# A change to a kernel

A Trainium2 kernel in raw Bass. Each change is traced through the code before it is run; then its result is given, and at the end why.

## The inputs

From the reference program:

~~~python
kernel_name = 'mk_xattn_ffn_d1_seqx_r4_3e3110'
~~~

The reference program's inputs, by name, type and shape:

~~~text
x: float32 [1, 2048, 256]
ctx_1024: float32 [1, 1601, 256]
L0_xattn_Wq: float32 [256, 256]
L0_xattn_bq: float32 [256]
L0_xattn_Wk: float32 [256, 256]
L0_xattn_bk: float32 [256]
L0_xattn_Wv: float32 [256, 256]
L0_xattn_bv: float32 [256]
L0_xattn_Wo: float32 [256, 256]
L0_xattn_bo: float32 [256]
L0_ffn_W_in: float32 [256, 1024]
L0_ffn_b_in: float32 [1024]
L0_ffn_W_out: float32 [1024, 256]
L0_ffn_b_out: float32 [256]
~~~

## The kernel

This version passes the check below. Parts that the changes do not touch are left out, as marked.

~~~python
import concourse.bass as bass
from concourse import mybir
from contextlib import ExitStack
import numpy as np
T = 2048
TC = 1601
D = 256
FF = 1024
NA, NB = 128, 16
NS, NG, NJ = 64, 16, 4
NM = 32
TOPK = int(2 * np.log(T))
AF = TC // NB
AP = 112
def shape_tables():
    a, b = np.arange(NA), np.arange(NB)
    F = np.zeros((NA, NS, 2))
    for s in range(NS):
        F[:, s, 0] = np.cos(2 * np.pi * ((s * a) % NA) / NA)
        F[:, s, 1] = -np.sin(2 * np.pi * ((s * a) % NA) / NA)
    F[:, 0, 1] = 1.0 - 2.0 * (a % 2)
    U = np.zeros((NS, NM, NB, 2))
    V = np.zeros((NS, NM, NB, 2))
# ... lines 24 to 44 left out
    P = V * (sign / D)[:, :, None, None]
    rows = [AF + 1 if x < TC - AF * NB else AF for x in range(NB)]
    ind = np.stack([F[0:rows[x]].sum(0) for x in range(NB)], 1)
    EK = np.zeros((2, NA, NS, 2))
# ... lines 49 to 53 left out
    def by_row(x):
        return x.reshape(NG, NJ, NM, 32).transpose(1, 2, 0, 3).reshape(128, -1)
    out = {
        "F": F.reshape(NA, 128),
        "IN1": np.tile(ind[:, 1].reshape(1, 128), (128, 1)),
        "IN0": np.tile(ind[:, 0].reshape(1, 128), (128, 1)),
        "IND": ind.reshape(NG, 128).T,
        "BO": np.concatenate([np.tile([float(NA), 0.0], NB), np.zeros(96)])[:, None],
# ... lines 62 to 65 left out
        "G": np.concatenate([np.tile(np.eye(NG), (NJ, 1)), np.zeros((64, NG))], 0),
# ... lines 67 to 82 left out
def build(nc, x, ctx_in, wqT, wkT, wvT, wo, winT, wout, cols, rows, tabf, tabi, tabr, turn, out, at):
    f32, bf16, f16 = mybir.dt.float32, mybir.dt.bfloat16, mybir.dt.float16
    ALU, ACT, AX = mybir.AluOpType, mybir.ActivationFunctionType, mybir.AxisListType
    MAGIC = 12582912.0
    YS = 2048.0
    TAKEN = -3.3e38
    NCONST = 384 + tabr.shape[1]
    es = ExitStack()
    with es:
        SL = 4096
        arena = es.enter_context(nc.sbuf_tensor("arena", [128, 9 * SL], f32))
        def slot(n, cols=SL, skip=0):
            return arena[:, n * SL + skip:n * SL + skip + cols]
# ... lines 96 to 99 left out
        BU = slot(4, 2048).rearrange("p (g c) -> p g c", g=NG)
        MIX = slot(4, 2048, 2048).rearrange("p (g c) -> p g c", g=NG)
# ... lines 102 to 105 left out
        H = arena[:, 1 * SL:5 * SL].rearrange("p (f t) -> p f t", f=8)
# ... lines 107 to 111 left out
        def sb(name, shape, dt=f32):
            return es.enter_context(nc.sbuf_tensor(name, shape, dt))
        tabs = sb("tabs", [128, NCONST])
        def tb(name, p=128):
            return tabs[0:p, at[name][0]:at[name][1]]
        def tb3(name):
            return tb(name).rearrange("p (g c) -> p g c", g=NG)
# ... lines 119 to 129 left out
        scr = sb("scr", [128, 4, 1024])
# ... lines 131 to 136 left out
        pr2 = scr[:, 1, 0:512].rearrange("p (g c) -> p g c", g=NG)
        own = scr[0:NS, 1, 512:1024]
        ins = sb("ins", [NS, 2, NM])
        wide = sb("wide", [128, 2, 512])
# ... lines 141 to 143 left out
        def small(n, p=128):
            sq[0] += n
            return sm[0:p, sq[0] - n:sq[0]]
# ... lines 147 to 153 left out
        mean, thr = m32[:, 16:32], small(2)
        negmx, zr, rz, eqrow, neq = (small(1) for _ in range(5))
        m16 = small(16, NB)
        v16, exv, eqv = small(16), small(16), small(16)
        cand = scr[0:NB, 2, 0:256]
        left = scr[0:NB, 2, 256:256 + 128]
        left2 = scr[:, 2, 512:512 + 256]
        r1, r2 = small(16), small(16)
        wx, wm, wom = small(8), small(8), small(8)
# ... lines 163 to 165 left out
        ysc, yrho, hsc, sc1, sc2 = small(1), small(1), small(1), small(8), small(1)
        a1, a2 = small(1, 1), small(1, 1)
        ones = sb("ones", [128, 128])
        inv = sb("inv", [1, 128])
        identb = sb("identb", [128, 128], f16)
        ps = es.enter_context(nc.psum_tensor("ps", [128, 8, 512], f32))
        def sem(name):
            return es.enter_context(nc.semaphore(name))
        names = ("ld_F ld_in ld_turn ld_wqk ld_tab ld_wv ld_win ld_wout ld_col ld_row "
                 "pe dve_link act_link pool_const ind_ready ind0_ready x2b_ready nz_ready "
                 "xh_a xh_d qt_ready wqk_ready qc_ready ucol_ready bb_ready cb_ready ss1_ready ss2_ready wini_ready win_ready woui_ready woutq_ready wvo_ready bvo_ready bvb_ready gram_a gram_d ab_ready own_ready "
                 "mean_ready shift_ready wide_zero cand_ready v16_ready ex_ready eq_ready zr_ready rz_ready pre_ready wn_ready "
                 "vh_ready mix_a mix_d os_a os_d tr_a x2_ready sd_ready "
                 "var_ready rs_ready y_a y_d yt_ready am_ready sc1_ready winq_a winq_d "
                 "wom_ready wg_ready gf_ready rf_ready yu_a yu_d yhi_p yrho_ready yq_ready h_ready hm_ready hsc_ready "
                 "yq_scale hi_p hi_a n_a n_d lo_d of_a o_d o_p o_last out_done ct_ready ones_ready pool_chain iv_a x2_p y_p xt_a identb_ready").split()
        S = {n: sem(n) for n in names}
        ld_ctx = [sem(f"ld_ctx{i}") for i in range(5)]
        ld_xs = [sem(f"ld_x{i}") for i in range(4)]
        order = []
        order += [("HT", 0)] + [("CD", i) for i in range(8)] + [("GG", 0), ("GG", 1), ("SM", 0)]
        order += [("KP", i) for i in range(4)] + [("XD", i) for i in range(4)] + [("KP", 4), ("KP", 5)]
        order += [("XD", i) for i in range(4, 8)] + [("CB", 0), ("WVO", 0), ("BVO", 0), ("KP", 6), ("KP", 7)]
        order += [("VP", i) for i in range(4)]
        order += [("GR", 0), ("GR", 1), ("WG1", 0), ("UU", 0), ("VP", 4), ("UU", 1), ("IN", 0), ("VP", 5), ("WG2", 0), ("IN", 1)]
        order += [("VP", 6), ("ME", 0), ("TM", 0), ("SH", 0), ("VP", 7), ("VP", 8), ("BC", 0)]
        order += [("VP", 9), ("VP", 10), ("EQ", 0), ("VP", 11), ("VP", 12), ("EE", 0), ("VP", 13), ("VP", 14), ("VP", 15)]
        order += [("OO", i) for i in range(8)] + [("WB", 0), ("WB", 1), ("TR", 0), ("TR", 1)]
        for i in range(6):
# ... lines 195 to 199 left out
        emptied = {
            "HT": lambda i: [],
            "CD": lambda i: [(S["ct_ready"], i + 1)],
            "GG": lambda i: [(S["wqk_ready"], i + 1), (S["qc_ready"], i + 1)],
            "SM": lambda i: [(S["ucol_ready"], 1)],
            "CB": lambda i: [(S["cb_ready"], 1)],
            "XD": lambda i: [(S["xt_a"], i + 1)],
            "KP": lambda i: [(S["qt_ready"], i + 1)],
            "GR": lambda i: [(S["gram_a"], i + 1), (S["gram_d"], i + 1)],
            "WVO": lambda i: [(S["wvo_ready"], 1)],
            "BVO": lambda i: [(S["bvo_ready"], 1)],
            "UU": lambda i: [(S["ab_ready"], i + 1)],
            "VP": lambda i: [(S["vh_ready"], i + 1 + (i > 0))],
            "IN": lambda i: [(S["own_ready"], i + 1)],
            "ME": lambda i: [(S["mean_ready"], 1)],
            "EE": lambda i: [(S["mix_a"], 1), (S["mix_d"], 1)],
            "SH": lambda i: [(S["shift_ready"], 1)],
            "WG1": lambda i: [(S["wg_ready"], 1)],
            "WG2": lambda i: [(S["gf_ready"], 1)],
            "WB": lambda i: [(S["winq_d" if i else "winq_a"], 1)],
            "TM": lambda i: [(S["cand_ready"], 1)],
            "BC": lambda i: [(S["v16_ready"], 1)],
            "EQ": lambda i: [(S["pre_ready"], 1)],
            "OO": lambda i: [(S["os_a" if i % 2 == 0 else "os_d"], i // 2 + 1)],
            "TR": lambda i: [(S["tr_a"], i + 1)],
            "IV": lambda i: [iv_emptied(i)],
            "TY": lambda i: [(S["yt_ready"], i + 1)],
            "AM": lambda i: [(S["yq_scale"], 1)],
            "M1": lambda i: [(S["h_ready"], i // 2 + 1 if i < 2 * PAIRS else i + 1 - PAIRS)],
            "HM": lambda i: [(S["hsc_ready"], 1)],
            "M2": lambda i: [stored(i)],
        }
        POOL_SUMS = (4, 6)
        def added(i):
            by_pool = sum(k <= i for k in POOL_SUMS)
            return (S["x2_p"], by_pool) if i in POOL_SUMS else (S["x2_ready"], i + 1 - by_pool)
        def iv_emptied(i):
            return (S["iv_a"], sum(k <= i for k in POOL_SUMS)) if i in POOL_SUMS else added(i)
        Y_BLOCKS = {"y_a": (0, 1, 4, 5, 8, 9, 12, 13), "y_p": (2, 3, 6, 7, 10, 11, 14, 15)}
        def y_done(*blocks):
            counts = [(k, sum(b <= max(blocks) for b in own)) for k, own in Y_BLOCKS.items() if set(own) & set(blocks)]
            return [(S[k], n) for k, n in counts]
        PAIRS = 13
        POOL_FINALS = (5,)
        ACT_HIGHS = (4, 7, 10, 13, 14, 15)
        POOL_HIGHS = tuple(n for n in range(16) if n not in ACT_HIGHS)
        STORES = (0, 1, 2, 3, 4, 6, 5)
        def piece(h, n):
            return h[:, n % 8, 1024 * (n // 8):1024 * (n // 8) + 1024]
        def low_piece(n):
            f, c = n % 8, n // 8
            return (Hlo5 if f < 4 else Hlo8)[:, f % 4, 1024 * c:1024 * c + 1024]
        def hidden_done(n):
            return n + 1 if n < PAIRS else 2 * n + 2 - PAIRS
        def high_done(n):
            by_act = sum(k <= n for k in ACT_HIGHS)
            return (S["hi_a"], by_act) if n in ACT_HIGHS else (S["hi_p"], n + 1 - by_act)
        def stored(i):
            by_pool = sum(k <= i for k in POOL_FINALS)
            return (S["o_p"], by_pool) if i in POOL_FINALS else (S["o_d"], i + 1 - by_pool)
        def bank(stage, i):
            return ps[:, nth[stage, i] % 8, :]
        def filled(eng, stage, i):
            eng.wait_ge(S["pe"], nth[stage, i] + 1)
        def take_bank(pe, stage, i):
            n = nth[stage, i]
            if n >= 8:
                prev, k = order[n - 8]
                for s, v in emptied[prev](k):
                    pe.wait_ge(s, v)
            return bank(stage, i)
        block = es.enter_context(nc.Block())
        @block.sync
        def _(sp):
            for i, (c0, n) in enumerate(((0, 512), (512, 512), (1024, 1024), (2048, 1024), (3072, 1024))):
                sp.dma_start(cx[0:AP, c0:c0 + n], ctx_in[AP * c0:AP * (c0 + n)].rearrange("(a c) -> a c", a=AP)).then_inc(ld_ctx[i], 16)
            sp.wait_ge(ld_ctx[2], 16)
            sp.dma_start(wqT_s.rearrange("p h n -> p (h n)"), wqT).then_inc(S["ld_wqk"], 16)
            sp.dma_start(wkT_s.rearrange("p h n -> p (h n)"), wkT).then_inc(S["ld_wqk"], 16)
            sp.wait_ge(ld_ctx[3], 16)
            for i in range(4):
                sp.dma_start(xs[:, 1024 * i:1024 * i + 1024], x[i]).then_inc(ld_xs[i], 16)
                if i == 1:
                    sp.dma_start(tabs[:, 128:384], tabi).then_inc(S["ld_in"], 16)
            sp.dma_start(wvT_s.rearrange("p h n -> p (h n)"), wvT).then_inc(S["ld_wv"], 16)
            sp.dma_start(wo_s.rearrange("p h n -> p (h n)"), wo).then_inc(S["ld_wv"], 16)
            sp.dma_start(tabs[:, 384:NCONST], tabr).then_inc(S["ld_tab"], 16)
            sp.dma_start(wraw[:, 0:2048], winT).then_inc(S["ld_win"], 16)
            sp.dma_start(wraw[:, 2048:4096], wout).then_inc(S["ld_wout"], 16)
            sp.dma_start(BU.rearrange("p g c -> p (g c)"), turn).then_inc(S["ld_turn"], 16)
            sp.dma_start(rowv[:], rows[0:1, :].to_broadcast([128, 2 * D])).then_inc(S["ld_row"], 16)
            for i in STORES:
                sp.wait_ge(*stored(i))
                sp.dma_start(out[i], xs[:, 512 * i:512 * i + 512]).then_inc(S["out_done"], 16)
            sp.wait_ge(S["o_last"], 1)
            sp.dma_start(out[7, :, 0:256], xs[:, 3584:3840]).then_inc(S["out_done"], 16)
            sp.wait_ge(S["out_done"], 9 * 16)
        def reciprocal_root(e, lo, hi, chain, first):
            r, n_, w = rs[:, lo:hi], nt[:, lo:hi], mv[:, lo:hi, 1]
            chain(first)
            chain(e.scalar_tensor_tensor(out=n_, in0=w, scalar=1e-5, in1=r, op0=ALU.add, op1=ALU.mult))
            chain(e.scalar_tensor_tensor(out=n_, in0=n_, scalar=-0.5, in1=r, op0=ALU.mult, op1=ALU.mult))
            chain(e.scalar_tensor_tensor(out=r, in0=n_, scalar=1.5, in1=r, op0=ALU.add, op1=ALU.mult))
            return e.scalar_tensor_tensor(out=nmr[:, lo:hi], in0=mv[:, lo:hi, 0], scalar=-1.0, in1=r,
                                          op0=ALU.mult, op1=ALU.mult)
        @block.gpsimd
        def _(pool):
            g = nc.gpsimd
            chained = [0]
            def chain(ins_):
                chained[0] += 1
                ins_.then_inc(S["pool_chain"], 1)
                pool.wait_ge(S["pool_chain"], chained[0])
            g.memset(ones[:], 1.0).then_inc(S["ones_ready"], 1)
            pool.wait_ge(S["ones_ready"], 1)
            g.memset(one, 1.0)
            g.memset(inv[:], 1.0 / 32767.0)
            g.memset(posM, MAGIC)
# ... lines 318 to 322 left out
            g.memset(wide[:], 0.0).then_inc(S["wide_zero"], 1)
            g.memset(MIX, 0.0).then_inc(S["nz_ready"], 1)
            pool.wait_ge(S["ld_in"], 16)
            i4 = indr[:].rearrange("p (s b r) -> p s b r", b=NB, r=2)
            g.tensor_copy(i4, tb("IN1").rearrange("p (s r) -> p s r", r=2).unsqueeze(2).to_broadcast([128, NS, NB, 2]))\
             .then_inc(S["ind0_ready"], 1)
            pool.wait_ge(S["ind0_ready"], 1)
            g.tensor_copy(i4[:, :, 0, :], tb("IN0").rearrange("p (s r) -> p s r", r=2)).then_inc(S["ind_ready"], 1)
            pool.wait_ge(S["ld_tab"], 16)
            g.tensor_copy(identb[:], tb("I")).then_inc(S["identb_ready"], 1)
            win3 = wraw[:, 0:2048].rearrange("p (f d) -> p f d", f=8)
            wou3 = wraw[:, 2048:4096].rearrange("p (f d) -> p f d", f=8)
            pool.wait_ge(S["ss1_ready"], 1)
            for f in range(8):
                ins_ = g.tensor_scalar(wint[:, f, :], win3[:, f, :], ss1[:, f:f + 1], 1.0, ALU.mult, ALU.mult)
            ins_.then_inc(S["wini_ready"], 1)
            pool.wait_ge(S["wini_ready"], 1)
            g.tensor_copy(winq_t, wint).then_inc(S["win_ready"], 1)
            pool.wait_ge(S["ss2_ready"], 1)
            pool.wait_ge(S["win_ready"], 1)
            for f in range(8):
                ins_ = g.tensor_scalar(wint[:, f, :], wou3[:, f, :], ss2[:, f:f + 1], 1.0, ALU.mult, ALU.mult)
            ins_.then_inc(S["woui_ready"], 1)
            pool.wait_ge(S["woui_ready"], 1)
            g.tensor_copy(woutq[:], wint).then_inc(S["woutq_ready"], 1)
            x3 = xs.rearrange("p (b d) -> p b d", b=NB)
            y3 = yn.rearrange("p (b d) -> p b d", b=NB)
            for n, i in enumerate(POOL_SUMS):
                pool.wait_ge(S["iv_a"], n + 1)
                g.tensor_tensor(xs[:, 512 * i:512 * i + 512], scr[:, n, 0:512], xs[:, 512 * i:512 * i + 512], ALU.add).then_inc(S["x2_p"], 1)
            def normalise(n):
                pool.wait_ge(S["rs_ready"], n + 3)
                for b in Y_BLOCKS["y_p"]:
                    if b // 8 == n:
                        g.tensor_scalar(y3[:, b, :], x3[:, b, :], rs[:, b:b + 1], nmr[:, b:b + 1], ALU.mult, ALU.add).then_inc(S["y_p"], 1)
            yt3 = qt.rearrange("p (h t) -> p h t", h=2)
            def y_high(c):
                pool.wait_ge(S["yt_ready"], 2 * c + 2)
                g.tensor_scalar(yhi[:, :, 512 * c:512 * c + 512], yt3[:, :, 512 * c:512 * c + 512], YS, 1.0, ALU.mult, ALU.mult)\
                 .then_inc(S["yhi_p"], 1)
            def high(n):
                pool.wait_ge(S["h_ready"], hidden_done(n))
                g.tensor_scalar(piece(Hhi, n), piece(H, n), gf[:, n % 8:n % 8 + 1], 1.0, ALU.mult, ALU.mult).then_inc(S["hi_p"], 1)
            def biased(q):
                qs = slice(4 * q, 4 * q + 4)
                g.tensor_tensor(x3[:, qs, :], x3[:, qs, :], rowv[:, D:2 * D].unsqueeze(1).to_broadcast([128, 4, D]), ALU.add)\
                 .then_inc(S["x2b_ready"], 1)
# ... lines 370 to 372 left out
            y_high(1)
            pool.wait_ge(S["yq_ready"], 3)
            y_high(2)
            y_high(3)
            pool.wait_ge(S["gf_ready"], 1)
            pool.wait_ge(S["ld_row"], 16)
            pool.wait_ge(S["yt_ready"], 8)
            for k, n in enumerate(POOL_HIGHS):
                if 1 <= k <= 4:
                    biased(k - 1)
                if k == 4:
                    pool.wait_ge(S["yu_a"], 4)
                    pool.wait_ge(S["yhi_p"], 4)
                high(n)
            def final(k):
                i = POOL_FINALS[k]
                pool.wait_ge(S["of_a"], k + 1)
                g.tensor_tensor(xs[:, 512 * i:512 * i + 512], fin[:, k, :], xs[:, 512 * i:512 * i + 512], ALU.add).then_inc(S["o_p"], 1)
            pool.wait_ge(S["x2b_ready"], 4)
            for k in range(len(POOL_FINALS)):
                final(k)
        def windows(w):
            return bass.AP(tensor=w.tensor, offset=w.offset + 1, ap=[list(w.ap[0]), [4, 4], [1, 4], [1, NB]])
        def wide_rows(part):
            return wide[:, part, :].rearrange("p (x l b r) -> p r x l b", x=4, l=4, r=2)[:, part]
        def kernel_rows(j, lag):
            return MIX[32 * j:32 * j + 32, :, 32 * j:32 * j + 32].rearrange("p g (x b r) -> p x g b r", x=4, r=2)[:, :, :, 3 - lag, :]
        def spectrum_rows(j, lag):
            o = bank("EE", 0)[32 * lag:32 * lag + 32, :]
            return o.rearrange("p (x g j r) -> p x g j r", x=4, g=NG, j=NJ)[:, :, :, j, :]
        def spectrum(h, q):
            return cx[:, h * 2048:(h + 1) * 2048].rearrange("p (b s r) -> p b s r", b=NB, r=2)[:, :, 16 * q:16 * q + 16]
        def spread(buf, h, bq):
            v = buf[:, h * 2048:(h + 1) * 2048].rearrange("p (s b r) -> p b s r", b=NB, r=2)
            return v[:, 4 * bq:4 * bq + 4]
        @block.scalar
        def _(act):
            a = nc.scalar
            linked = [0]
            def link(ins_):
                linked[0] += 1
                ins_.then_inc(S["act_link"], 1)
                act.wait_ge(S["act_link"], linked[0])
# ... lines 416 to 419 left out
            for i in range(8):
                filled(act, "CD", i)
                a.copy(spread(ct, i % 2, i // 2), bank("CD", i).rearrange("p (b s r) -> p b s r", b=4, r=2)).then_inc(S["ct_ready"], 1)
            x3 = xs.rearrange("p (b d) -> p b d", b=NB)
            xh3 = xh.rearrange("p (b d) -> p b d", b=NB)
            y3 = yn.rearrange("p (b d) -> p b d", b=NB)
            def normalise_x(k):
                act.wait_ge(S["var_ready"], k + 1)
                a.activation(sd[:, 8 * k:8 * k + 8], mv[:, 8 * k:8 * k + 8, 1], ACT.Sqrt, bias=eps).then_inc(S["sd_ready"], 1)
                act.wait_ge(S["rs_ready"], k + 1)
                for b in range(8 * k + 4, 8 * k + 8):
                    ins_ = a.activation(xh3[:, b, :], x3[:, b, :], ACT.Identity, bias=nmr[:, b:b + 1], scale=rs[:, b:b + 1])
                ins_.then_inc(S["xh_a"], 1)
            for h in range(2):
                filled(act, "GG", h)
                a.copy(wqk[:, h, :], bank("GG", h)[:, 0:256]).then_inc(S["wqk_ready"], 1)
            for h in range(2):
                a.mul(vbc[:, h, :], bank("GG", h)[:, 256:257].to_broadcast([128, 128]), 1.0 / D).then_inc(S["qc_ready"], 1)
            normalise_x(0)
            def x_spectrum(*units):
                for i in units:
                    filled(act, "XD", i)
                    a.copy(spread(xt, i % 2, i // 2), bank("XD", i).rearrange("p (b s r) -> p b s r", b=4, r=2)).then_inc(S["xt_a"], 1)
            x_spectrum(0, 1, 2, 3)
            normalise_x(1)
            x_spectrum(4, 5, 6, 7)
            filled(act, "WVO", 0)
            a.copy(wvo[:].rearrange("p h n -> p (h n)"), bank("WVO", 0)).then_inc(S["wvo_ready"], 1)
            filled(act, "BVO", 0)
            a.copy(bvo[:], bank("BVO", 0)[:, 0:D]).then_inc(S["bvo_ready"], 1)
            for i in range(2):
                filled(act, "GR", i)
                for j in (0, 1):
                    q = slice(32 * j, 32 * j + 32)
                    ins_ = a.copy(gram[q, 8 * i:8 * i + 8, :],
                                  bank("GR", i).rearrange("p (g c) -> p g c", g=8)[q, :, q])
                ins_.then_inc(S["gram_a"], 1)
            a.activation(warm[:, 0:1], one, ACT.Exp)
            act.wait_ge(S["v16_ready"], 1)
            link(a.mul(negmx, v16[:, 0:1], -1.0))
            act.wait_ge(S["shift_ready"], 1)
            a.activation(ex, m32, ACT.Exp, bias=negmx).then_inc(S["ex_ready"], 1)
            a.activation(exv[:, 0:TOPK], v16[:, 0:TOPK], ACT.Exp, bias=negmx, accum_out=zr).then_inc(S["zr_ready"], 1)
            filled(act, "EE", 0)
            act.wait_ge(S["nz_ready"], 1)
            act.wait_ge(S["rz_ready"], 1)
            for lag in (0, 1):
                for j in range(NJ):
                    ins_ = a.mul(kernel_rows(j, lag), spectrum_rows(j, lag), rz[32 * j:32 * j + 32])
            ins_.then_inc(S["mix_a"], 1)
            for i in range(0, 8, 2):
                filled(act, "OO", i)
                a.copy(spectrum(0, i // 2), bank("OO", i).rearrange("p (s b r) -> p b s r", b=NB, r=2)).then_inc(S["os_a"], 1)
            filled(act, "WB", 0)
            a.copy(winq[:, 0, :], bank("WB", 0).bitcast(f16)).then_inc(S["winq_a"], 1)
            def transposed(*units):
                for i in units:
                    filled(act, "TY", i)
                    y = bank("TY", i).rearrange("p (h t) -> p h t", h=2)
                    a.copy(qt.rearrange("p (h t) -> p h t", h=2)[:, :, 256 * i:256 * i + 256], y).then_inc(S["yt_ready"], 1)
            def normalise(n):
                act.wait_ge(S["rs_ready"], n + 3)
                for b in Y_BLOCKS["y_a"]:
                    if b // 8 == n:
                        a.activation(y3[:, b, :], x3[:, b, :], ACT.Identity, bias=nmr[:, b:b + 1], scale=rs[:, b:b + 1]).then_inc(S["y_a"], 1)
            def turned(i):
                filled(act, "TR", i)
                a.copy(ct[:, 512 * i:512 * i + 512], bank("TR", i)).then_inc(S["tr_a"], 1)
            def deviation(n):
                act.wait_ge(S["var_ready"], n + 3)
                a.activation(sd[:, 8 * n:8 * n + 8], mv[:, 8 * n:8 * n + 8, 1], ACT.Sqrt, bias=eps).then_inc(S["sd_ready"], 1)
            def taken(n):
                filled(act, "IV", POOL_SUMS[n])
                a.copy(scr[:, n, 0:512], bank("IV", POOL_SUMS[n])).then_inc(S["iv_a"], 1)
            turned(0)
            turned(1)
# ... lines 496 to 510 left out
            def y_round(c):
                a.mul(n16[:, c, :].rearrange("p (h t) -> p h t", h=2), yt3[:, :, 512 * c:512 * c + 512], ysc).then_inc(S["yu_a"], 1)
            a.activation(warm[:, 1:2], one, ACT.Gelu)
            act.wait_ge(S["yq_scale"], 1)
            a.mul(n16[:, 0, 512:1024], yt3[:, 1, 0:512], ysc).then_inc(S["yu_a"], 1)
            y_round(1)
            y_round(2)
            act.wait_ge(S["sc1_ready"], 1)
            def gelu(n, k=0, count=2):
                c, f = n // 8, n % 8
                t0 = 1024 * c + 512 * k
                b0 = nth["M1", 2 * n + k] % 8
                filled(act, "M1", 2 * n + k + count - 1)
                a.activation(H[:, f, t0:t0 + 512 * count], ps[:, b0:b0 + count, :].rearrange("p n c -> p (n c)"), ACT.Gelu,
                             bias=colv[:, 6 + f:7 + f], scale=sc1[:, f:f + 1]).then_inc(S["h_ready"], 1)
            def high(n):
                act.wait_ge(S["h_ready"], hidden_done(n))
                a.mul(piece(Hhi, n), piece(H, n), gf[:, n % 8:n % 8 + 1]).then_inc(S["hi_a"], 1)
            for n in range(PAIRS):
                gelu(n)
# ... lines 531 to 543 left out
            def rounded(n):
                if n >= 8:
                    act.wait_ge(S["lo_d"], n - 7)
                a.mul(n16[:, n % 8, :], piece(H, n), hsc).then_inc(S["n_a"], 1)
            def descaled(k):
                i = POOL_FINALS[k]
                act.wait_ge(S["gf_ready"], 1)
                filled(act, "M2", i)
                a.mul(fin[:, k, :], bank("M2", i), sc2).then_inc(S["of_a"], 1)
            a.mul(n16[:, 0, 512:1024], piece(H, 0)[:, 512:1024], hsc).then_inc(S["n_a"], 1)
            for n in range(1, 16):
                rounded(n)
# ... lines 556 to 561 left out
        def _(dve):
            v = nc.vector
            linked = [0]
            def link(ins_):
                linked[0] += 1
                ins_.then_inc(S["dve_link"], 1)
                dve.wait_ge(S["dve_link"], linked[0])
            x3 = xs.rearrange("p (b d) -> p b d", b=NB)
            xh3 = xh.rearrange("p (b d) -> p b d", b=NB)
            def vproj(*units):
                for i in units:
                    filled(dve, "VP", i)
                    v.scalar_tensor_tensor(out=xh[:, 256 * i:256 * i + 256], in0=bvo[:], scalar=tb("IND")[:, i:i + 1],
                                           in1=bank("VP", i)[:, 0:256], op0=ALU.mult, op1=ALU.add).then_inc(S["vh_ready"], 1)
            def normalise_x(k):
                dve.wait_ge(S["sd_ready"], k + 1)
                reciprocal_root(v, 8 * k, 8 * k + 8, link, v.reciprocal(rs[:, 8 * k:8 * k + 8], sd[:, 8 * k:8 * k + 8])).then_inc(S["rs_ready"], 1)
                for b in range(8 * k, 8 * k + 4):
                    ins_ = v.tensor_scalar(xh3[:, b, :], x3[:, b, :], mv[:, b, 0:1], rs[:, b:b + 1], ALU.subtract, ALU.mult)
                ins_.then_inc(S["xh_d"], 1)
            dve.wait_ge(S["ld_col"], 16)
            link(v.tensor_tensor(bqbk, colv[:, 0:2], colv[:, 2:4], ALU.mult))
            link(v.reduce_sum(bsum, bqbk, AX.X))
            v.tensor_scalar(bsum, bsum, float(TC) / D, None, ALU.mult).then_inc(S["bb_ready"], 1)
            v.tensor_copy(bvb, colv[:, 4:6].unsqueeze(2).to_broadcast([128, 2, 128])).then_inc(S["bvb_ready"], 1)
            def statistics_x(*chunks):
                for i in chunks:
                    dve.wait_ge(ld_xs[i], 16)
                    for b in range(4 * i, 4 * i + 4):
                        ins_ = v.bn_stats(st[:, b, :], x3[:, b, :])
                    if i % 2:
                        link(ins_)
                        for b in range(4 * i - 4, 4 * i + 4):
                            ins_ = v.bn_aggr(mv[:, b, :], st[:, b, :])
                        ins_.then_inc(S["var_ready"], 1)
            def weighted(*units):
                for i in units:
                    h, c = i % 2, i // 2
                    filled(dve, "KP", i)
                    v.scalar_tensor_tensor(out=qt[:, h * 2048 + c * 512:h * 2048 + c * 512 + 512], in0=indr[:, 512 * c:512 * c + 512],
                                           scalar=ucol[:, h:h + 1], in1=bank("KP", i), op0=ALU.mult, op1=ALU.add)\
                     .then_inc(S["qt_ready"], 1)
# ... lines 604 to 621 left out
            link(v.tensor_scalar(wx, wx, 1e-8, None, ALU.max))
            v.tensor_scalar(sc1, wx, 1.0 / (127.0 * YS), None, ALU.mult).then_inc(S["sc1_ready"], 1)
            link(v.reciprocal(ss1, wx))
            v.tensor_scalar(ss1, ss1, 127.0, None, ALU.mult).then_inc(S["ss1_ready"], 1)
            weighted(6, 7)
            dve.wait_ge(S["ld_wout"], 16)
            link(v.tensor_reduce(wom, wou3, AX.X, ALU.max, apply_absolute_value=True))
            link(v.tensor_scalar(wom, wom, 1e-8, None, ALU.max))
            link(v.reciprocal(ss2, wom))
            v.tensor_scalar(ss2, ss2, 127.0, None, ALU.mult).then_inc(S["ss2_ready"], 1)
            link(v.scalar_tensor_tensor(out=bnd, in0=colv[:, 6:14], scalar=-1.0, in1=colv[:, 6:14], op0=ALU.mult, op1=ALU.max))
            link(v.scalar_tensor_tensor(out=bnd, in0=wx, scalar=257.0, in1=bnd, op0=ALU.mult, op1=ALU.add))
# ... lines 634 to 638 left out
            vproj(0)
            dve.wait_ge(S["vh_ready"], 1)
            v.scalar_tensor_tensor(out=xh[:, 0:256], in0=rowv[:, 0:D], scalar=tb("BO"), in1=xh[:, 0:256],
                                   op0=ALU.mult, op1=ALU.add).then_inc(S["vh_ready"], 1)
            vproj(1)
            def gram_rows(i):
                filled(dve, "GR", i)
                for j in (2, 3):
                    q, c = slice(32 * j, 32 * j + 32), slice(32 * j - 64, 32 * j - 32)
                    ins_ = v.tensor_copy(gram[q, 8 * i:8 * i + 8, :],
                                         bank("GR", i).rearrange("p (g c) -> p g c", g=8)[q, :, c])
                ins_.then_inc(S["gram_d"], 1)
            def powers(h):
                gs = slice(8 * h, 8 * h + 8)
                filled(dve, "UU", h)
                link(v.tensor_tensor(pr1[:, gs], bank("UU", h)[:, 0:256].rearrange("p (g c) -> p g c", g=8), tb3("U")[:, gs], ALU.mult))
                link(v.tensor_reduce(ab[:, gs], pr1[:, gs], AX.X, ALU.add))
                v.tensor_tensor(pr2[:, gs], tb3("P")[:, gs], ab[:, gs].unsqueeze(2).to_broadcast([128, 8, 32]), ALU.mult)\
                 .then_inc(S["ab_ready"], 1)
            def owned(h):
                filled(dve, "IN", h)
                o = own[:, 256 * h:256 * h + 256]
                link(v.tensor_tensor(o.rearrange("s (g c) -> s g c", g=8), bank("IN", h)[0:NS, 0:256].rearrange("s (g c) -> s g c", g=8),
                                     tb("G", NS)[:, 8 * h:8 * h + 8].unsqueeze(2).to_broadcast([NS, 8, NM]), ALU.mult))
                v.tensor_reduce(ins[:, h, :], o.rearrange("s (g c) -> s c g", g=8), AX.X, ALU.add).then_inc(S["own_ready"], 1)
# ... lines 664 to 679 left out
            filled(dve, "ME", 0)
            v.tensor_scalar(mean, bank("ME", 0)[:, 0:NB], cshift, None, ALU.add).then_inc(S["mean_ready"], 1)
            vproj(6)
            filled(dve, "TM", 0)
# ... lines 684 to 700 left out
            last_v = v16[:, TOPK - 1:TOPK]
            link(v.tensor_scalar(eq, m32, last_v, None, ALU.is_equal))
            v.reduce_sum(eqrow, eq[:, 16:32], AX.X).then_inc(S["eq_ready"], 1)
            link(v.tensor_scalar(eqv[:, 0:TOPK], v16[:, 0:TOPK], last_v, None, ALU.is_equal))
            v.tensor_tensor_scan(pre[:, 0:16], ones[:, 0:NB], eq[:, 0:16], 0.0, ALU.mult, ALU.add)
            v.tensor_tensor_scan(pre[:, 16:32], ones[:, 0:NB], eq[:, 16:32], 0.0, ALU.mult, ALU.add)
# ... lines 707 to 715 left out
                ins_ = v.scalar_tensor_tensor(out=tied[:, half], in0=pre[:, half], scalar=thr[:, k:k + 1], in1=tied[:, half],
                                              op0=ALU.is_le, op1=ALU.mult)
            link(ins_)
            dve.wait_ge(S["wide_zero"], 1)
            for part in range(2):
                v.tensor_tensor(wide_rows(part), windows(tied), windows(above), ALU.add).then_inc(S["wn_ready"], 1)
            dve.wait_ge(S["zr_ready"], 1)
            v.reciprocal(rz, zr).then_inc(S["rz_ready"], 1)
            vproj(9, 10, 11, 12)
            filled(dve, "EE", 0)
            dve.wait_ge(S["rz_ready"], 1)
            dve.wait_ge(S["nz_ready"], 1)
            for lag in (2, 3):
                for j in range(NJ):
                    ins_ = v.tensor_scalar(kernel_rows(j, lag), spectrum_rows(j, lag), rz[32 * j:32 * j + 32], None, ALU.mult)
            ins_.then_inc(S["mix_d"], 1)
            vproj(13, 14)
            for i in range(1, 8, 2):
                if i == 5:
                    vproj(15)
                filled(dve, "OO", i)
                v.tensor_copy(spectrum(1, i // 2), bank("OO", i).rearrange("p (s b r) -> p b s r", b=NB, r=2)).then_inc(S["os_d"], 1)
            filled(dve, "WB", 1)
            v.tensor_copy(winq[:, 1, :], bank("WB", 1).bitcast(f16)).then_inc(S["winq_d"], 1)
            y3 = yn.rearrange("p (b d) -> p b d", b=NB)
            def residual(i):
                filled(dve, "IV", i)
                v.tensor_tensor(xs[:, 512 * i:512 * i + 512], bank("IV", i), xs[:, 512 * i:512 * i + 512], ALU.add)\
                 .then_inc(S["x2_ready"], 1)
            def statistics(i):
                dve.wait_ge(*added(i))
                for b in (2 * i, 2 * i + 1):
                    ins_ = v.bn_stats(st[:, b, :], x3[:, b, :])
                return ins_
            def spreads(n):
                for b in range(8 * n, 8 * n + 8):
                    ins_ = v.bn_aggr(mv[:, b, :], st[:, b, :])
                ins_.then_inc(S["var_ready"], 1)
            def roots(n):
                q = slice(8 * n, 8 * n + 8)
                dve.wait_ge(S["sd_ready"], n + 3)
                reciprocal_root(v, 8 * n, 8 * n + 8, link, v.reciprocal(rs[:, q], sd[:, q])).then_inc(S["rs_ready"], 1)
            def largest(k):
                for s_, n in y_done(*range(4 * k, 4 * k + 4)):
                    dve.wait_ge(s_, n)
                return v.tensor_reduce(ym[:, k:k + 1], yn[:, 1024 * k:1024 * k + 1024], AX.X, ALU.max, apply_absolute_value=True)
# ... lines 762 to 780 left out
            v.tensor_scalar(ydiag, tb("I"), am, 1.0 / 32767.0, ALU.mult, ALU.mult).then_inc(S["am_ready"], 1)
            filled(dve, "AM", 0)
            link(v.reduce_max(yb, bank("AM", 0)[:, 0:128], AX.X))
            v.reciprocal(ysc, yb).then_inc(S["yq_scale"], 1)
            v.tensor_scalar(yrho, yb, YS, None, ALU.mult).then_inc(S["yrho_ready"], 1)
            dve.wait_ge(S["yq_scale"], 1)
            dve.wait_ge(S["yt_ready"], 2)
            yt3 = qt.rearrange("p (h t) -> p h t", h=2)
            v.tensor_scalar(n16[:, 0, 0:512], yt3[:, 0, 0:512], ysc, None, ALU.mult).then_inc(S["yu_d"], 1)
            dve.wait_ge(S["yrho_ready"], 1)
            def y_low(c, *halves):
                n3 = n16[:, c, :].rearrange("p (h t) -> p h t", h=2)
                for hs in halves:
                    v.scalar_tensor_tensor(out=ylo[:, hs, 512 * c:512 * c + 512], in0=n3[:, hs], scalar=yrho, in1=yhi[:, hs, 512 * c:512 * c + 512],
                                           op0=ALU.mult, op1=ALU.subtract).then_inc(S["yq_ready"], 1)
# ... lines 796 to 819 left out
            v.tensor_scalar(hdiag, tb("I"), am, 1.0 / 32767.0, ALU.mult, ALU.mult).then_inc(S["hm_ready"], 1)
            filled(dve, "HM", 0)
            link(v.reduce_max(hb, bank("HM", 0)[:, 0:128], AX.X))
            v.reciprocal(hsc, hb).then_inc(S["hsc_ready"], 1)
            v.tensor_scalar(rf, gf, hb, None, ALU.mult).then_inc(S["rf_ready"], 1)
            dve.wait_ge(S["hsc_ready"], 1)
            v.tensor_scalar(n16[:, 0, 0:512], piece(H, 0)[:, 0:512], hsc, None, ALU.mult).then_inc(S["n_d"], 1)
            dve.wait_ge(S["rf_ready"], 1)
            dve.wait_ge(S["n_d"], 1)
            def low(n):
                f = n % 8
                dve.wait_ge(*high_done(n))
                dve.wait_ge(S["n_a"], n + 1)
                v.scalar_tensor_tensor(out=low_piece(n), in0=n16[:, n % 8, :], scalar=rf[:, f:f + 1], in1=piece(Hhi, n),
                                       op0=ALU.mult, op1=ALU.subtract).then_inc(S["lo_d"], 1)
            def final(i):
                filled(dve, "M2", i)
                v.scalar_tensor_tensor(out=xs[:, 512 * i:512 * i + 512], in0=bank("M2", i), scalar=sc2,
                                       in1=xs[:, 512 * i:512 * i + 512], op0=ALU.mult, op1=ALU.add)\
                 .then_inc(S["o_d"], 1)
# ... lines 840 to 853 left out
        def _(pe):
            t = nc.tensor
            F = tb("F")
            def done(ins_):
                ins_.then_inc(S["pe"], 1)
            def keep_clock(i, n):
                o = take_bank(pe, "HT", i)
                for _ in range(n):
                    last = t.matmul(o[:, 0:256], ones[:].bitcast(bf16)[:, 0:128], ones[:].bitcast(bf16), start=True, stop=True)
                done(last)
# ... lines 864 to 866 left out
            def ctx_forward(i, ks):
                bq, h = i // 2, i % 2
                for k in ks:
                    b = 4 * bq + k
                    last = t.matmul(bank("CD", i)[:, 128 * k:128 * k + 128], cx[0:AP, 256 * b + 128 * h:256 * b + 128 * h + 128],
                                    F[0:AP, :], start=True, stop=True)
                return last
# ... lines 874 to 897 left out
            def weigh(*units):
                for i in units:
                    h, c = i % 2, i // 2
                    o = take_bank(pe, "KP", i)
                    for k in range(2):
                        last = t.matmul(o, wqk[:, k, 128 * h:128 * h + 128], ct[:, 2048 * k + 512 * c:2048 * k + 512 * c + 512],
                                        start=(k == 0), stop=(k == 1))
                    done(last)
            def x_forward(*units):
                for i in units:
                    bq, h = i // 2, i % 2
                    if h == 0:
                        pe.wait_ge(S["xh_a" if bq % 2 else "xh_d"], bq // 2 + 1)
                    o = take_bank(pe, "XD", i)
                    for k in range(4):
                        b = 4 * bq + k
                        last = t.matmul(o[:, 128 * k:128 * k + 128], xh[:, 256 * b + 128 * h:256 * b + 128 * h + 128],
                                        F, start=True, stop=True)
                    done(last)
            def vproj(*units):
                for i in units:
                    o = take_bank(pe, "VP", i)
                    for k in range(2):
                        c0 = 2048 * k + 128 * i
                        last = t.matmul(o[:, 0:256], ct[:, c0:c0 + 128], wvo[:, k, :], start=(k == 0), stop=(k == 1))
                    done(last)
# ... lines 924 to 952 left out
            def gramian(i):
                pe.wait_ge(S["qt_ready"], 4 * i + 4)
                o = take_bank(pe, "GR", i)
                for m in range(8):
                    for k in range(2):
                        for j in (0, 64):
                            c0 = 2048 * k + 128 * (8 * i + m) + j
                            last = t.matmul(o[j:j + 64, 64 * m:64 * m + 64], qt[:, c0:c0 + 64], xt[:, c0:c0 + 64],
                                            start=(k == 0), stop=(k == 1))
                done(last)
            def second_step(i):
                pe.wait_ge(S["gram_a"], i + 1)
                pe.wait_ge(S["gram_d"], i + 1)
                o = take_bank(pe, "UU", i)
                for m in range(8):
                    for j in (0, 64):
                        last = t.matmul(o[j:j + 64, 32 * m:32 * m + 32], BU[j:j + 64, 8 * i + m, j:j + 64],
                                        gram[j:j + 64, 8 * i + m, :], start=True, stop=True)
                done(last)
# ... lines 972 to 980 left out
            def sum_bins(h):
                pe.wait_ge(S["ab_ready"], h + 1)
                o = take_bank(pe, "IN", h)
                done(t.matmul(o[0:NS, 0:256], tb("J"), pr2[:, 8 * h:8 * h + 8].rearrange("p g c -> p (g c)"), start=True, stop=True))
# ... lines 985 to 1012 left out
            vproj(11, 12)
            o = take_bank(pe, "EE", 0)
            for part, kernel_ in enumerate(("ER", "EI")):
                pe.wait_ge(S["wn_ready"], part + 1)
                for x in range(4):
                    last = t.matmul(o[:, 384 - 128 * x:512 - 128 * x], wide[:, part, 128 * x:128 * x + 128], tb(kernel_),
                                    start=(part == 0 and x == 0), stop=(part == 1 and x == 3))
            done(last)
            vproj(13, 14, 15)
            def attend(*units):
                for i in units:
                    q, h = i // 2, i % 2
                    pe.wait_ge(S["vh_ready"], 4 * q + 5)
                    pe.wait_ge(S["mix_a"], 1)
                    pe.wait_ge(S["mix_d"], 1)
                    o = take_bank(pe, "OO", i)
                    for m in range(4):
                        g = 4 * q + m
                        last = t.matmul(o[:, 128 * m:128 * m + 128], xh[:, 256 * g + 128 * h:256 * g + 128 * h + 128], MIX[:, g, :],
                                        start=True, stop=True)
                    done(last)
            def turn(i):
                o = take_bank(pe, "TR", i)
                for m in range(2):
                    for h in range(2):
                        c0 = 2048 * h + 128 * (2 * i + m)
                        last = t.transpose(o[:, 256 * m + 128 * h:256 * m + 128 * h + 128], cx[:, c0:c0 + 128], tb("I"))
                done(last)
            def inverse(i):
                pe.wait_ge(S["tr_a"], i + 1)
                done(t.matmul(take_bank(pe, "IV", i), tb("FT"), ct[:, 512 * i:512 * i + 512], start=True, stop=True))
            attend(0, 1, 2, 3, 4, 5, 6, 7)
            pe.wait_ge(S["identb_ready"], 1)
            pe.wait_ge(S["win_ready"], 1)
            for h in range(2):
# ... lines 1048 to 1050 left out
                done(last)
            pe.wait_ge(S["os_a"], 4)
            pe.wait_ge(S["os_d"], 4)
            turn(0)
            turn(1)
# ... lines 1056 to 1063 left out
            def transpose_y(*units):
                for i in units:
                    for s_, n in y_done(2 * i, 2 * i + 1):
                        pe.wait_ge(s_, n)
                    o = take_bank(pe, "TY", i)
                    for h in range(2):
                        for m in range(2):
                            b = 2 * i + m
                            last = t.transpose(o[:, 256 * h + 128 * m:256 * h + 128 * m + 128],
                                               yn[:, 256 * b + 128 * h:256 * b + 128 * h + 128], tb("I"))
                    done(last)
            def hidden_high(n, k):
                c, f = 2 * (n // 8) + k, n % 8
                o = take_bank(pe, "M1", 2 * n + k)
                pe.wait_ge(S["yhi_p"], c + 1)
                for h in range(2):
                    t.matmul(o, winq[:, h, 128 * f:128 * f + 128], yhi[:, h, 512 * c:512 * c + 512], start=(h == 0), stop=False)
            def hidden_low(n, k):
                c, f = 2 * (n // 8) + k, n % 8
                for h in range(2):
                    pe.wait_ge(S["yq_ready"], c + 2 if c else h + 1)
                    last = t.matmul(bank("M1", 2 * n + k), winq[:, h, 128 * f:128 * f + 128], ylo[:, h, 512 * c:512 * c + 512],
                                    start=False, stop=(h == 1))
                return last
# ... lines 1088 to 1111 left out
            def product(n, part, start=False, stop=False, tokens=range(8)):
                c, f = n // 8, n % 8
                for k in tokens:
                    t0 = 128 * (8 * c + k)
                    o = bank("M2", 4 * c + k // 2)
                    last = t.matmul(o[:, 256 * (k % 2):256 * (k % 2) + 256], part[:, f, t0:t0 + 128] if part is Hhi else
                                    part[:, f % 4, t0:t0 + 128], woutq[:, f, :], start=(start and k % 2 == 0), stop=(stop and k % 2 == 1))
                return last
            def high_products(n, tokens=range(8)):
                pe.wait_ge(*high_done(n))
                if n % 8 == 0:
                    for i in range(4):
                        take_bank(pe, "M2", n // 2 + i)
                return product(n, Hhi, start=(n % 8 == 0), tokens=tokens)
            def low_products(n):
                pe.wait_ge(S["lo_d"], n + 1)
                return product(n, Hlo5 if n % 8 < 4 else Hlo8)
            def last_products(n):
                pe.wait_ge(*high_done(n))
                pe.wait_ge(S["lo_d"], n + 1)
                for k in range(0, 8, 2):
                    product(n, Hhi, tokens=(k, k + 1))
                    done(product(n, Hlo8, stop=True, tokens=(k, k + 1)))
# ... lines 1135 to 1161 left out
def kernel(x, ctx_1024, L0_xattn_Wq, L0_xattn_bq, L0_xattn_Wk, L0_xattn_bk, L0_xattn_Wv, L0_xattn_bv,
# ... lines 1163 to 1165 left out
    def cols(v):
        return np.asarray(v).reshape(-1, 128).T
    def halves(w):
        return np.asarray(w).reshape(2, 128, -1).transpose(1, 0, 2)
# ... lines 1170 to 1187 left out
    aps = {k: nc.dram_tensor(k + "_dram", v.shape, mybir.dt.from_np(v.dtype), kind="ExternalInput").ap()
           for k, v in arrays.items()}
    out = nc.dram_tensor("out_dram", (8, NA, 2 * D), mybir.dt.float32, kind="ExternalOutput").ap()
# ... lines 1191 to 1194 left out
~~~

## The check

Each version is built for the chip and then run in the instruction-level simulator with its race detector on. The run must end, and the outputs must be finite and agree with the reference within bounds. A version can fail by a data race, a semaphore race, a deadlock, NaN or inf, wrong values, a read of memory that it has not written, or a refusal by the build. The simulator fills memory that was never written with NaN and refuses most reads of bytes that still belong to an earlier tile. The race detector takes semaphore waits and drains, with what follows from them, as order. Queue order serves between TensorE's matmuls and transposes, except in the row-tile case below; on another engine it does not order a compute instruction's write after an earlier compute instruction's read, whatever the distance. It also counts as data races, when nothing orders them, two engines on one PSUM bank and 32-partition quadrant, reads included; two matmuls from different row tiles of one tiling mode into one bank and quadrant; and two Pool instructions in which different Q7 cores both read or both write the same 16 partitions, the cores being counted from each operand's start partition. A wait on an engine's compute instruction covers its earlier compute instructions. Most reads of SBUF or PSUM bytes last written under another tensor's name are refused, padding included.

## Change 1, to the kernel above

~~~diff
--- before.py
+++ after.py
@@ -175,7 +175,7 @@
                  "pe dve_link act_link pool_const ind_ready ind0_ready x2b_ready nz_ready "
                  "xh_a xh_d qt_ready wqk_ready qc_ready ucol_ready bb_ready cb_ready ss1_ready ss2_ready wini_ready win_ready woui_ready woutq_ready wvo_ready bvo_ready bvb_ready gram_a gram_d ab_ready own_ready "
                  "mean_ready shift_ready wide_zero cand_ready v16_ready ex_ready eq_ready zr_ready rz_ready pre_ready wn_ready "
-                 "vh_ready mix_a mix_d os_a os_d tr_a x2_ready sd_ready "
+                 "vh_ready mix_a mix_d mix_p lag_a lag_d os_a os_d tr_a x2_ready sd_ready "
                  "var_ready rs_ready y_a y_d yt_ready am_ready sc1_ready winq_a winq_d "
                  "wom_ready wg_ready gf_ready rf_ready yu_a yu_d yhi_p yrho_ready yq_ready h_ready hm_ready hsc_ready "
                  "yq_scale hi_p hi_a n_a n_d lo_d of_a o_d o_p o_last out_done ct_ready ones_ready pool_chain iv_a x2_p y_p xt_a identb_ready").split()
@@ -302,6 +302,12 @@
             chain(e.scalar_tensor_tensor(out=r, in0=n_, scalar=1.5, in1=r, op0=ALU.add, op1=ALU.mult))
             return e.scalar_tensor_tensor(out=nmr[:, lo:hi], in0=mv[:, lo:hi, 0], scalar=-1.0, in1=r,
                                           op0=ALU.mult, op1=ALU.mult)
+        def kernel_rows(j, lag):
+            return MIX[32 * j:32 * j + 32, :, 32 * j:32 * j + 32].rearrange("p g (x b r) -> p x g b r", x=4, r=2)[:, :, :, 3 - lag, :]
+        def scaled_lag(lag):
+            return scr[32 * lag:32 * lag + 32, 0, 0:512]
+        def scaled_rows(j, lag):
+            return scaled_lag(lag).rearrange("p (x g j r) -> p x g j r", x=4, g=NG, j=NJ)[:, :, :, j, :]
         @block.gpsimd
         def _(pool):
             g = nc.gpsimd
@@ -347,6 +353,13 @@
             g.tensor_copy(woutq[:], wint).then_inc(S["woutq_ready"], 1)
             x3 = xs.rearrange("p (b d) -> p b d", b=NB)
             y3 = yn.rearrange("p (b d) -> p b d", b=NB)
+            pool.wait_ge(S["lag_a"], 1)
+            for j in range(NJ):
+                g.tensor_copy(kernel_rows(j, 0), scaled_rows(j, 0))
+            pool.wait_ge(S["lag_d"], 1)
+            for j in (0, 1):
+                ins_ = g.tensor_copy(kernel_rows(j, 2), scaled_rows(j, 2))
+            ins_.then_inc(S["mix_p"], 1)
             for n, i in enumerate(POOL_SUMS):
                 pool.wait_ge(S["iv_a"], n + 1)
                 g.tensor_tensor(xs[:, 512 * i:512 * i + 512], scr[:, n, 0:512], xs[:, 512 * i:512 * i + 512], ALU.add).then_inc(S["x2_p"], 1)
@@ -395,8 +408,6 @@
             return bass.AP(tensor=w.tensor, offset=w.offset + 1, ap=[list(w.ap[0]), [4, 4], [1, 4], [1, NB]])
         def wide_rows(part):
             return wide[:, part, :].rearrange("p (x l b r) -> p r x l b", x=4, l=4, r=2)[:, part]
-        def kernel_rows(j, lag):
-            return MIX[32 * j:32 * j + 32, :, 32 * j:32 * j + 32].rearrange("p g (x b r) -> p x g b r", x=4, r=2)[:, :, :, 3 - lag, :]
         def spectrum_rows(j, lag):
             o = bank("EE", 0)[32 * lag:32 * lag + 32, :]
             return o.rearrange("p (x g j r) -> p x g j r", x=4, g=NG, j=NJ)[:, :, :, j, :]
@@ -463,10 +474,11 @@
             filled(act, "EE", 0)
             act.wait_ge(S["nz_ready"], 1)
             act.wait_ge(S["rz_ready"], 1)
-            for lag in (0, 1):
-                for j in range(NJ):
-                    ins_ = a.mul(kernel_rows(j, lag), spectrum_rows(j, lag), rz[32 * j:32 * j + 32])
-            ins_.then_inc(S["mix_a"], 1)
+            a.mul(scaled_lag(0), bank("EE", 0)[0:32, :], rz[0:32]).then_inc(S["lag_a"], 1)
+            for j in range(NJ):
+                a.mul(kernel_rows(j, 1), spectrum_rows(j, 1), rz[32 * j:32 * j + 32])
+            act.wait_ge(S["lag_d"], 1)
+            a.copy(kernel_rows(3, 2), scaled_rows(3, 2)).then_inc(S["mix_a"], 1)
             for i in range(0, 8, 2):
                 filled(act, "OO", i)
                 a.copy(spectrum(0, i // 2), bank("OO", i).rearrange("p (s b r) -> p b s r", b=NB, r=2)).then_inc(S["os_a"], 1)
@@ -725,10 +737,11 @@
             filled(dve, "EE", 0)
             dve.wait_ge(S["rz_ready"], 1)
             dve.wait_ge(S["nz_ready"], 1)
-            for lag in (2, 3):
-                for j in range(NJ):
-                    ins_ = v.tensor_scalar(kernel_rows(j, lag), spectrum_rows(j, lag), rz[32 * j:32 * j + 32], None, ALU.mult)
-            ins_.then_inc(S["mix_d"], 1)
+            v.tensor_scalar(scaled_lag(2), bank("EE", 0)[64:96, :], rz[64:96], None, ALU.mult).then_inc(S["lag_d"], 1)
+            for j in range(NJ):
+                v.tensor_scalar(kernel_rows(j, 3), spectrum_rows(j, 3), rz[32 * j:32 * j + 32], None, ALU.mult)
+            dve.wait_ge(S["lag_d"], 1)
+            v.tensor_copy(kernel_rows(2, 2), scaled_rows(2, 2)).then_inc(S["mix_d"], 1)
             vproj(13, 14)
             for i in range(1, 8, 2):
                 if i == 5:
@@ -1025,6 +1038,7 @@
                     pe.wait_ge(S["vh_ready"], 4 * q + 5)
                     pe.wait_ge(S["mix_a"], 1)
                     pe.wait_ge(S["mix_d"], 1)
+                    pe.wait_ge(S["mix_p"], 1)
                     o = take_bank(pe, "OO", i)
                     for m in range(4):
                         g = 4 * q + m
~~~

### Trace

1. Diff by hunk.
- Names: `mix_p lag_a lag_d` added, three semaphores.
- Helpers: `kernel_rows` moves above the Pool block. `scaled_lag(lag)` is `scr[32*lag:32*lag+32, 0, 0:512]`, and `scaled_rows(j, lag)` is a strided view of it.
- Pool: six `g.tensor_copy` from `scr` plane 0 into `MIX`, after `lag_a` and `lag_d`. The last one increments `mix_p`.
- The old `kernel_rows` is removed from its later place.
- ACT: lag 0 is scaled once into `scr`. Lag 1 is written directly as four muls. One copy, j=3 lag 2, carries `mix_a`.
- DVE: lag 2 is scaled once into `scr`. Lag 3 is written directly. One copy, j=2 lag 2, carries `mix_d`.
- PE: `attend` also waits `mix_p`.

2. Semaphores. Each new one gets a single increment: `lag_a` from ACT's mul, `lag_d` from DVE's scaling, `mix_p` from Pool's sixth copy. All waits are for 1, with no clears, so no two increments can meet one wait in different orders. The printed name list is roughly a hundred names plus nine load semaphores, under the 256 on the core, of which some are reserved. Closed.

3. Is every lag/row pair written? Lag 0, j=0..3: Pool. Lag 1, j=0..3: ACT. Lag 2: j=0,1 Pool, j=2 DVE, j=3 ACT. Lag 3, j=0..3: DVE. Sixteen blocks, each once. Within `MIX[32j:32j+32, :, 32j:32j+32]` the index `3 - lag` picks separate pairs of columns, so writes by different engines touch disjoint bytes. Closed.

4. Shapes. The 32 columns split as x=4, b=4, r=2, and `kernel_rows` is p, x, g, r = 32, 4, 16, 2. `scaled_rows` splits 512 = 4·16·4·2 and fixes j, leaving 32, 4, 16, 2. They match. Pool reads and writes only SBUF, so its lack of PSUM access is not met. The PSUM reads stay on ACT and DVE.

5. Does scaling by `rz[0:32]` or `rz[64:96]` in place of `rz[32*j:...]` alter values? Before, the same spectrum quadrant was multiplied by all four quadrants of `rz` for the four j. `zr` comes from `exv`, made from `v16`, whose bank is the "BC" stage. The "BC" matmul lines are left out. All four blocks share one softmax normaliser if `v16` is a broadcast, which the stage suggests. No value fault is visible.

6. PSUM conflict on the EE bank? ACT reads `bank("EE", 0)[0:32, :]` and quadrant 1 through `spectrum_rows(j, 1)`; DVE reads `[64:96, :]` and quadrant 3. No quadrant is shared between engines. Is the bank released too early? EE is emptied by `mix_a` 1 and `mix_d` 1, each carried by the last instruction of its engine's group, which covers earlier reads. Closed.

7. `scr` plane 0 before the new writes. `pr1`'s definition is left out; DVE's `powers` uses it and links its readers. EE's matmuls wait `wn_ready`, which DVE increments after `powers`, so writers behind `filled(..., "EE", 0)` come later than those accesses. Afterwards: `taken(0)` writes `scr[:, 0, 0:512]` on ACT behind `filled(act, "IV", 4)`. PE's IV comes after `attend`, which waits `mix_a`, `mix_d` and `mix_p`. So Pool's, DVE's and ACT's reads of the scaled rows are ordered before that write. Closed by `pe.wait_ge(S["mix_p"], 1)`.

8. Reads of the scaled rows. Pool's lag 0 follows `lag_a`. Pool's lag 2, ACT's copy and DVE's copy follow `lag_d` ≥ 1. Each reader waits for the writer, DVE on itself included. Closed.

9. Deadlock? ACT needs `lag_d`; DVE gives it after EE, `rz_ready` and `nz_ready`, none of which depends on the new ACT lines. Pool reaches `lag_a` after `ss2_ready` and its `wint` work, fed by DVE earlier. PE waits `mix_p` only in `attend`, after EE is issued. VP 13 to 15 need `vh_ready` and reused banks only. No cycle.

10. Pool against itself. The passing Pool instructions printed here start at partition 0, so core k has partitions 16k to 16k+15 in each. Five of the six new ones do not. The check counts cores from each operand's start partition:
- j=0, lag 0: read 0–31, written 0–31; core 0 has 0–15, core 1 has 16–31.
- j=1, lag 0: written at start 32; core 0 writes 32–47, core 1 writes 48–63.
- j=3, lag 0: core 0 writes 96–111, core 1 writes 112–127.
- j=0 and 1, lag 2: read at start 64; core 0 reads 64–79, core 1 reads 80–95.
Among the six copies each slice keeps the same core: no conflict inside the group.

11. Against earlier full-width Pool instructions. First `g.memset(MIX, 0.0)`: core 2 writes 32–47 of the very bytes core 0 later writes. It increments `nz_ready`; ACT runs `act.wait_ge(S["nz_ready"], 1)` before the mul that gives `lag_a`, and Pool waits `lag_a`. Ordered. The memsets and `wint` work before `woui_ready` are covered by Pool's own wait on it.

12. The nearest one remains: `g.tensor_copy(woutq[:], wint).then_inc(S["woutq_ready"], 1)`. It covers 128 partitions, so core 2 writes 32–47 and core 4 reads 64–79. What orders it before the new copies? Pool's next wait is `pool.wait_ge(S["lag_a"], 1)`, then `lag_d`. Those come from ACT and DVE, and the printed lines leading to them wait on EE, `nz_ready`, `rz_ready` and similar. None waits `woutq_ready`, and Pool does not either. PE lines 985 to 1012 are partly left out; no printed line before `attend` consumes `woutq`, whose reader is `product`.

13. Does program order serve? The Trainium skill's GPSIMD page says consecutive Pool instructions are not a barrier between the Q7 cores: a core starts instruction N+1 once its share of N is done. So core 0 may begin kernel row j=1, writing 32–47, while core 2 still writes `woutq` there. The bytes differ, `MIX` against `woutq`. The check, however, names different cores that both read or both write the same 16 partitions, and counts read against read too, which reads as a rule about partitions and not bytes. On that reading j=1, lag 0 conflicts on write, and j=0, lag 2 conflicts on read (core 0 against core 4 at 64–79).

14. After the group: the POOL_SUMS additions are full width, but wait `iv_a`, which follows IV, which follows `mix_p`. Ordered.

15. Weighing. Values, slots, banks and waits among engines close. The fault left is the unordered pair on Pool: the `woutq` copy and the quadrant-shifted `kernel_rows(1, 0)` copy, with different Q7 cores on partitions 32–47. It does not depend on schedule, since no printed wait joins them. The doubt is whether the rule asks for shared bytes, or a left-out line supplies the order. The forecast is a data race.

Verdict before the run: it fails with a data race (chance of passing: 33 in 100).

### Result

The version passed the check. It also gave the right result on a Trainium2 chip.

## Why change 1 passed

A near version failed with a data race:

~~~text
PsumBankConflict: PSUM bank conflict (core 0): Activation READ(ps) and the earlier DVE READ(ps) both use PSUM bank 1, partitions 64-95, and nothing orders them: the earlier instruction is DVE instruction #138 and engine Activation is only synchronized with DVE instructions through #129.
[cut]
~~~

From that version to this one (the hunks that bear on the fault; 2 others are left out):

~~~diff
--- before.py
+++ after.py
@@ -305,7 +305,8 @@
         def kernel_rows(j, lag):
             return MIX[32 * j:32 * j + 32, :, 32 * j:32 * j + 32].rearrange("p g (x b r) -> p x g b r", x=4, r=2)[:, :, :, 3 - lag, :]
-        ACT_ROWS = tuple((j, 1) for j in range(NJ)) + ((0, 2),)
-        DVE_ROWS = tuple((j, 3) for j in range(NJ)) + ((1, 2), (2, 2), (3, 2))
-        first_lag = scr[0:32, 0, 0:512]
+        def scaled_lag(lag):
+            return scr[32 * lag:32 * lag + 32, 0, 0:512]
+        def scaled_rows(j, lag):
+            return scaled_lag(lag).rearrange("p (x g j r) -> p x g j r", x=4, g=NG, j=NJ)[:, :, :, j, :]
         @block.gpsimd
         def _(pool):
@@ -355,5 +356,8 @@
             pool.wait_ge(S["lag_a"], 1)
             for j in range(NJ):
-                ins_ = g.tensor_copy(kernel_rows(j, 0), first_lag.rearrange("p (x g j r) -> p x g j r", x=4, g=NG, j=NJ)[:, :, :, j, :])
+                g.tensor_copy(kernel_rows(j, 0), scaled_rows(j, 0))
+            pool.wait_ge(S["lag_d"], 1)
+            for j in (0, 1):
+                ins_ = g.tensor_copy(kernel_rows(j, 2), scaled_rows(j, 2))
             ins_.then_inc(S["mix_p"], 1)
             for n, i in enumerate(POOL_SUMS):
@@ -471,8 +475,9 @@
             act.wait_ge(S["nz_ready"], 1)
             act.wait_ge(S["rz_ready"], 1)
-            a.mul(first_lag, bank("EE", 0)[0:32, :], rz[0:32]).then_inc(S["lag_a"], 1)
-            for j, lag in ACT_ROWS:
-                ins_ = a.mul(kernel_rows(j, lag), spectrum_rows(j, lag), rz[32 * j:32 * j + 32])
-            ins_.then_inc(S["mix_a"], 1)
+            a.mul(scaled_lag(0), bank("EE", 0)[0:32, :], rz[0:32]).then_inc(S["lag_a"], 1)
+            for j in range(NJ):
+                a.mul(kernel_rows(j, 1), spectrum_rows(j, 1), rz[32 * j:32 * j + 32])
+            act.wait_ge(S["lag_d"], 1)
+            a.copy(kernel_rows(3, 2), scaled_rows(3, 2)).then_inc(S["mix_a"], 1)
             for i in range(0, 8, 2):
                 filled(act, "OO", i)
@@ -733,7 +738,9 @@
             dve.wait_ge(S["rz_ready"], 1)
             dve.wait_ge(S["nz_ready"], 1)
-            for j, lag in DVE_ROWS:
-                ins_ = v.tensor_scalar(kernel_rows(j, lag), spectrum_rows(j, lag), rz[32 * j:32 * j + 32], None, ALU.mult)
-            ins_.then_inc(S["mix_d"], 1)
+            v.tensor_scalar(scaled_lag(2), bank("EE", 0)[64:96, :], rz[64:96], None, ALU.mult).then_inc(S["lag_d"], 1)
+            for j in range(NJ):
+                v.tensor_scalar(kernel_rows(j, 3), spectrum_rows(j, 3), rz[32 * j:32 * j + 32], None, ALU.mult)
+            dve.wait_ge(S["lag_d"], 1)
+            v.tensor_copy(kernel_rows(2, 2), scaled_rows(2, 2)).then_inc(S["mix_d"], 1)
             vproj(13, 14)
             for i in range(1, 8, 2):
~~~

The easiest break was PSUM quadrant 2 of `bank("EE", 0)`, partitions 64-95. Its 32 rows feed four blocks of `MIX`, and sharing those blocks among engines tempts two engines into one quadrant.

In this version only DVE reads that quadrant: `v.tensor_scalar(scaled_lag(2), bank("EE", 0)[64:96, :], rz[64:96], None, ALU.mult)`. ACT waits `lag_d` and then copies `scaled_rows(3, 2)` from `scr` in SBUF. Pool waits `lag_d` too and copies j = 0 and 1. DVE copies j = 2 from `scr`. ACT's own PSUM reads stay on quadrants 0 and 1, and DVE's others on quadrant 3.

The near version split lag 2 between engines inside PSUM: `ACT_ROWS` held `(0, 2)` and `DVE_ROWS` held `(1, 2), (2, 2), (3, 2)`, each read through `spectrum_rows(j, lag)`. The message reports an Activation READ against an earlier DVE READ on bank 1, partitions 64-95, unordered. It gives engines and region but no source line. The printed `order` puts `("EE", 0)` at index 57, and 57 % 8 is bank 1; ACT's `(0, 2)` mul is its only read of partitions 64-95 there, so the pair is that mul and one of those DVE reads.

The rule is stated in the check and the message, and the Trainium skill's PSUM page supports it for the chip: colliding reads count, even ScalarE against VectorE.

The trace in hindsight. Step 15 and the verdict went wrong. They set `g.tensor_copy(woutq[:], wint)` against Pool's copy into `kernel_rows(1, 0)`, called the pair unordered because "no printed wait joins them", and forecast a data race. Step 13's reading of the rule, by partitions and not by bytes, follows the check's words. Step 12 is true of the printed lines, but it names only PE lines 985 to 1012 as left out; other PE, DVE and ACT lines before `lag_a` and `lag_d` are left out too, and any of them may wait `woutq_ready`.

The pass shows the pair was not reported. That a left-out line orders it is an inference; no printed line or run shows it.

Step 6 reached the real risk and closed it correctly. Step 5 accepted equal `rz` quadrants because the stage "suggests" a broadcast; the passing values and the chip result agree with it.

To carry over. When PSUM rows are split among engines, list the readers of each bank and 32-partition quadrant, reads against reads included. For two Pool instructions with different start partitions, look for a wait that orders them, and where lines are left out do not take the lack of a printed wait as proof of a race.
